# A change to a kernel

A Trainium2 kernel in raw Bass. Each change is traced through the code before it is run; then its result is given, and at the end why.

## The inputs

From the reference program:

~~~python
kernel_name = 'mk_seq_postln_d1_jaxref_r8_20844c'
_drawn_inputs = setup_inputs
def setup_inputs(seed: int=0):
    np.random.seed(seed)
    _w = jnp.asarray
    def _L0_attn_setup():
        import jax, jax.numpy as jnp
        import numpy as np
        HEADS = 16
        SEGS = 8
        def _rotate_half(x):
            x1, x2 = jnp.split(x, 2, axis=-1)
            return jnp.concatenate([-x2, x1], axis=-1)
        def _split_heads(t, h):
            b, n, dim = t.shape
            d = dim // h
            return t.reshape(b, n, h, d).transpose(0, 2, 1, 3).reshape(b * h, n, d)
        def _merge_heads(t, b, h):
            c, n, d = t.shape
            return t.reshape(b, h, n, d).transpose(0, 2, 1, 3).reshape(b, n, h * d)
        key = jax.random.key(seed)
        ks = jax.random.split(key, 5)
        b, n, dim = (2, 512, 128)
        x = jax.random.normal(ks[0], (b, n, dim), dtype=jnp.float32)
        w = lambda k: jax.random.normal(k, (dim, dim), dtype=jnp.float32) * 0.02
        return {'x': x, 'Wq': w(ks[1]), 'Wkv': w(ks[2]), 'Wo': w(ks[3]), 'bo': jnp.zeros((dim,), jnp.float32), 'Wo0': w(ks[4]), 'bo0': jnp.zeros((dim,), jnp.float32)}
    _L0_attn_in = _L0_attn_setup()
    def _L0_ffn_setup():
        import jax, jax.numpy as jnp
        import numpy as np
        B, S, H, F, E = (4, 256, 128, 512, 8)
        key = jax.random.key(seed)
        ks = jax.random.split(key, 8)
        s = 1.0 / np.sqrt(H)
        sf = 1.0 / np.sqrt(F)
        return {'x': jax.random.normal(ks[0], (B, S, H), jnp.float32), 'wr': jax.random.uniform(ks[1], (H, E), jnp.float32, -s, s), 'br': jax.random.uniform(ks[2], (E,), jnp.float32, -s, s), 'w1': jax.random.uniform(ks[3], (E, H, F), jnp.float32, -s, s), 'b1': jax.random.uniform(ks[4], (E, F), jnp.float32, -s, s), 'w2': jax.random.uniform(ks[5], (E, F, H), jnp.float32, -sf, sf), 'b2': jax.random.uniform(ks[6], (E, H), jnp.float32, -sf, sf)}
    _L0_ffn_in = _L0_ffn_setup()
    _d = {'L0_attn_x': _L0_attn_in['x'], 'L0_attn_Wq': _L0_attn_in['Wq'], 'L0_attn_Wkv': _L0_attn_in['Wkv'], 'L0_attn_Wo': _L0_attn_in['Wo'], 'L0_attn_bo': _L0_attn_in['bo'], 'L0_attn_Wo0': _L0_attn_in['Wo0'], 'L0_attn_bo0': _L0_attn_in['bo0'], 'L0_ffn_wr': _L0_ffn_in['wr'], 'L0_ffn_br': _L0_ffn_in['br'], 'L0_ffn_w1': _L0_ffn_in['w1'], 'L0_ffn_b1': _L0_ffn_in['b1'], 'L0_ffn_w2': _L0_ffn_in['w2'], 'L0_ffn_b2': _L0_ffn_in['b2']}
    _x0 = _d['L0_attn_x']
    _d['L0_attn_x'] = jax.random.normal(jax.random.fold_in(jax.random.key(seed), 1), (32, 256, 128), dtype=_x0.dtype)
    del _x0
    return _d
def setup_inputs(seed=0):
    import zlib
    import numpy as np
    out = dict(_drawn_inputs(seed))
    spreads = {'L0_attn_bo': (0.0, 0.1), 'L0_attn_bo0': (0.0, 0.1)}
    factors = {'L0_attn_Wq': 8.0,
     'L0_attn_Wkv': 2.697,
     'L0_attn_Wo': 2.929,
     'L0_attn_Wo0': 5.347,
     'L0_ffn_b1': 3.136}
    for name, (base, spread) in spreads.items():
        noise = np.random.default_rng([zlib.crc32(name.encode()), seed]).standard_normal(out[name].shape)
        drawn = base * np.exp(spread * noise) if base else spread * noise
        out[name] = jnp.asarray(drawn.astype(out[name].dtype))
    for name, factor in factors.items():
        out[name] = (out[name] * factor).astype(out[name].dtype)
    return out
~~~

## The kernel

This version passes the check below. Parts that the changes do not touch are left out, as marked.

~~~python
from contextlib import ExitStack
import numpy as np
import concourse.bass as bass
from concourse import mybir
F32 = mybir.dt.float32
BF16 = mybir.dt.bfloat16
I32 = mybir.dt.int32
ACT = mybir.ActivationFunctionType
ALU = mybir.AluOpType
AX = mybir.AxisListType
P = 128
BATCHES, SEQ, DIM = 32, 256, 128
HEADS, HD = 16, 8
SEG = 32
WIN = 2 * SEG
UNITS = BATCHES * SEQ // P
TOKENS = BATCHES * SEQ
EXPERTS, FF = 8, 512
CH = FF // P
ROW = DIM + 4
REGION = TOKENS + P
TILES = 72
RING = 8
MASKED = -1e30
EPS = 1e-5
SCALE = float(HD) ** -0.5
CF = {}
CB = {}
def _layout(table, widths):
    at = 0
    for name, w in widths:
# ... lines 32 to 38 stand in the diff
    f = np.zeros((P, NF), np.float32)
    b = np.zeros((P, NB), np.float32)
    def put(a, table, name, v):
        lo, hi = table[name]
        a[:, lo:hi] = np.broadcast_to(v, (P, hi - lo))
    p = np.arange(P)
    put(f, CF, "ident", np.eye(P))
    inv_freq = (np.float32(1.0) / np.float32(10000.0) ** (np.arange(0, HD, 2, dtype=np.float32) / np.float32(HD)))
    angle = np.arange(SEQ, dtype=np.float32)[:, None] * inv_freq.astype(np.float32)[None, :]
    angle = np.concatenate([angle, angle], axis=-1).astype(np.float32)
# ... lines 49 to 54 stand in the diff
    heads = np.zeros((P, 2, P), np.float32)
    for n in range(32):
        pair, h = n // HEADS, n % HEADS
        heads[n, pair, h * HD:(h + 1) * HD] = 1.0
    put(f, CF, "heads", heads.reshape(P, -1))
    put(f, CF, "tok", p[:, None] + P * np.arange(4)[None])
    put(f, CF, "rev", 8.0 - np.arange(8)[None])
    put(f, CF, "first", REGION * np.arange(8)[None])
    put(f, CF, "part", p[:, None])
    put(f, CF, "half", -0.5)
    put(f, CF, "upto", 128.0 * np.arange(64)[None])
    e = np.arange(8)
    put(f, CF, "before", (e[None, :] <= e[:, None]).reshape(1, 64))
    put(f, CF, "tile", np.arange(TILES)[None])
    put(b, CB, "ident", np.eye(P))
    mask = np.zeros((P, 2, HEADS, SEG), np.float32)
    block, query = p // SEG % 2, p % SEG
    key = np.arange(SEG)
    causal = (block[:, None] == 1) & (key[None, :] > query[:, None])
    mask += np.where(causal, MASKED, 0.0)[:, None, None, :]
    mask[:SEG, 0] = MASKED
    put(b, CB, "mask", mask.reshape(P, -1))
    pick = np.zeros((4, 32, 2, HEADS, SEG), np.float32)
    for pair in range(2):
        for h in range(HEADS):
            pick[:3, pair * HEADS + h, pair, h] = 1.0
    put(b, CB, "pick", pick.reshape(P, -1))
    put(b, CB, "below", p[:, None] < p[None, :])
    put(b, CB, "ones", 1.0)
    return f, b.astype(mybir.dt.np(BF16))
def layer(nc, x, wq, wkv, wo, bo, wo0, bo0, wr, br, w1, b1, w2, b2, cf, cb, out):
    ctx = ExitStack()
    with ctx:
# ... lines 88 to 91 left out
        def sem(name):
            return ctx.enter_context(nc.semaphore(name))
        routed = nc.dram_tensor("routed_rows", [EXPERTS * REGION + P, ROW], F32).ap()
        x_rows = x.rearrange("b (c p) d -> b p c d", p=P)
        out_rows = out.rearrange("b n d -> (b n) d")
        cf_sb, cb_sb = sb("cf_sb", [P, NF]), sb("cb_sb", [P, NB], BF16)
        wq_sb, wkv_sb, wo_sb, wo0_sb = (sb(n, [P, P]) for n in ("wq_sb", "wkv_sb", "wo_sb", "wo0_sb"))
# ... lines 99 to 101 left out
        w1_sb = sb("w1_sb", [P, EXPERTS * FF])
        w2_sb = sb("w2_sb", [P, EXPERTS * CH * P])
        bias_in = sb("bias_in", [EXPERTS, FF + P])
        bias_rest = sb("bias_rest", [EXPERTS, 2, FF + P])
        bias_part = sb("bias_part", [EXPERTS, 3, FF + P], BF16)
        bias3 = sb("bias3", [3, EXPERTS, FF + P], BF16)
        def cfs(name, rows=P):
            lo, hi = CF[name]
            return cf_sb[0:rows, lo:hi]
        def cbs(name, rows=P):
            lo, hi = CB[name]
            return cb_sb[0:rows, lo:hi]
        ident, ident_b = cfs("ident"), cbs("ident")
# ... lines 115 to 118 left out
        xT = sb("xT", [P, 2, SEQ])
        k_cos, k_sin, q_cos, q_sin = (sb(n, [P, SEQ]) for n in ("k_cos", "k_sin", "q_cos", "q_sin"))
        qT = sb("qT", [P, 2, SEQ])
        kv_win = sb("kv_win", [P, 2, 8, 2, SEG])
        k_own = sb("k_own", [P, 2, HEADS, SEQ])
        V_STEP = 4 * P + 2 * HD
# ... lines 125 to 151 left out
        pad = sb("pad", [P, ROW])
        pad_at, pad_i = sb("pad_at", [P, 8]), sb("pad_i", [P, 8], I32)
# ... lines 154 to 172 left out
        weights_in, experts_in, biases_in, bias_parts_in = sem("weights_in"), sem("experts_in"), sem("biases_in"), sem("bias_parts_in")
        x_loaded = [sem(f"x_loaded{i}") for i in range(2)]
        setup_dve, setup_pool = sem("setup_dve"), sem("setup_pool")
        xT_made, xT_ready = sem("xT_made"), sem("xT_ready")
        k_made, k_turned, k_ready = sem("k_made"), sem("k_turned"), sem("k_ready")
        k_own_ready = [sem(f"k_own_ready{i}") for i in range(2)]
        q_made, q_turned, q_ready = sem("q_made"), sem("q_turned"), sem("q_ready")
        v_made, v_ready = sem("v_made"), sem("v_ready")
        x_bias_ready = sem("x_bias_ready")
        k_own_zero, rot_made, projection_read = (sem(n) for n in ("k_own_zero", "rot_made", "projection_read"))
        scores_made, max_ready, max_turned = sem("scores_made"), sem("max_ready"), sem("max_turned")
        neg_ready, part1_ready, part2_ready, max_parts_ready = (
            sem(n) for n in ("neg_ready", "part1_ready", "part2_ready", "max_parts_ready"))
        shifted, prob_ready, prob_t_ready = sem("shifted"), sem("prob_ready"), sem("prob_t_ready")
        tree_step, key_sum_ready, total_made, inverse_ready, inverse_wide, inverse_copied = (
            sem(n) for n in ("tree_step", "key_sum_ready", "total_made", "inverse_ready", "inverse_wide", "inverse_copied"))
        values_made, headed_ready = sem("values_made"), sem("headed_ready")
        attn_made, resid_ready, stats_ready, mv_ready, veps_ready, inv_ready, rstd_ready = (
            sem(n) for n in ("attn_made", "resid_ready", "stats_ready", "mv_ready", "veps_ready", "inv_ready", "rstd_ready"))
        row_ready, x1T_made, x1T_ready, route_made = sem("row_ready"), sem("x1T_made"), sem("x1T_ready"), sem("route_made")
        score_ready, top_ready, at_top_ready, keyed_ready, ktop_ready, chosen_ready = (
            sem(n) for n in ("score_ready", "top_ready", "at_top_ready", "keyed_ready", "ktop_ready", "chosen_ready"))
        rank_made, place8_ready, place_prod_ready, place_ready, place_i_ready, base_ready = (
            sem(n) for n in ("rank_made", "place8_ready", "place_prod_ready", "place_ready", "place_i_ready", "base_ready"))
# ... lines 197 to 202 stand in the diff
        sum2_ready, stats2_ready, mv2_ready, veps2_ready, rstd2_ready, done_ready, token_ready = (
            sem(n) for n in ("sum2_ready", "stats2_ready", "mv2_ready", "veps2_ready", "rstd2_ready", "done_ready", "token_ready"))
        tile_out = [sem(f"tile_out{i}") for i in range(RING)]
        WEIGHTS = 16 * 11
        def held(eng, count):
            return count if isinstance(count, int) else eng.compute_val(count)
        def settled(eng):
            eng.wait_ge(setup_pool, 1)
        def unit_loop(eng, slot):
            for k in range(12):
                slot(k, k // 4 * 2, k, k, k % 4)
            with eng.Fori(0, (UNITS - 16) // 8) as r:
                for half in range(2):
                    k0, b0 = eng.snap(r * 8 + (12 + 4 * half)), eng.snap(r * 4 + (6 + 2 * half))
                    for j in range(4):
                        slot(k0 + j, b0, 12, UNITS - 5, j)
            for j in range(4):
                k = UNITS - 4 + j
                slot(k, UNITS // 2 - 2, k, k, j)
# ... lines 222 to 233 left out
        def _(sp):
            sp.dma_start(cf_sb[:, :], cf).then_inc(weights_in, 16)
            sp.dma_start(x_in[:, 0], x_rows[0]).then_inc(x_loaded[0], 16)
            sp.dma_start(wq_sb[:, :], wq).then_inc(weights_in, 16)
            sp.dma_start(wkv_sb[:, :], wkv).then_inc(weights_in, 16)
            sp.dma_start(x_in[:, 1], x_rows[1]).then_inc(x_loaded[1], 16)
            sp.dma_start(cb_sb[:, :], cb).then_inc(weights_in, 16)
            sp.dma_start(wo_sb[:, :], wo).then_inc(weights_in, 16)
            sp.dma_start(wo0_sb[:, :], wo0).then_inc(weights_in, 16)
            sp.dma_start(wr_sb[:, :], wr).then_inc(weights_in, 16)
            sp.dma_start(br_sb[:, :], br.partition_broadcast(P)).then_inc(weights_in, 16)
            sp.dma_start(bo_sb[:, 1], bo.partition_broadcast(P)).then_inc(weights_in, 16)
            sp.dma_start(bo_sb[SEG:P, 0], bo.partition_broadcast(P - SEG)).then_inc(weights_in, 16)
            sp.dma_start(bo_sb[0:SEG, 0], bo0.partition_broadcast(SEG)).then_inc(weights_in, 16)
            sp.dma_start(bias_in[:, 0:FF], b1).then_inc(biases_in, 16)
            sp.dma_start(bias_in[:, FF:], b2).then_inc(biases_in, 16)
# ... lines 250 to 259 stand in the diff
                sp.dma_start(x_in[:, par], x_rows[bass.ds(batch, 1)].rearrange("b p c d -> (b p) c d")
                             if not isinstance(batch, int) else x_rows[batch]).then_inc(x_loaded[par], 16)
            def spread_k(batch, par):
                sp.wait_ge(k_ready, batch + 1)
                for h in range(HEADS):
# ... lines 265 to 281 stand in the diff
                    sp.wait_ge(token_ready, t - (RING - 1))
                at = sp.value_load(tile_row_i[0:1, bass.ds(t, 1)], min_val=0, max_val=EXPERTS * REGION)
                sp.dma_start(rows_in[:, j], routed[bass.ds(at, P), :]).then_inc(rows_loaded[j], 16)
            tile_loop(sp, slot)
            for i in range(RING):
                sp.wait_ge(tile_out[i], 16 * (TILES // RING))
        @block.tensor
        def _(pe):
            def turn_x(batch, par):
                pe.wait_ge(x_loaded[par], (batch // 2 + 1) * 16 if isinstance(batch, int) else batch * 8 + (8 if par else 16))
                for c in range(2):
                    mm = pe.transpose(B6[:, c * P:(c + 1) * P], x_in[:, par, c], ident)
                mm.then_inc(xT_made, 1)
            def project(batch, par, w, made):
                pe.wait_ge(xT_ready, batch + 1)
                pe.matmul(B6[:, 0:SEQ], w[:, :], xT[:, par], start=True, stop=True).then_inc(made, 1)
            def turn_v(batch, par):
                pe.wait_ge(k_ready, batch + 1)
                for pair in range(4):
                    mm = pe.transpose(B6[:, pair * P:(pair + 1) * P],
                                      kv_win[:, par, 2 * pair:2 * pair + 2].rearrange("p s b k -> p (s b k)"), ident)
                mm.then_inc(v_made, 1)
            def masks(c):
                for pair in range(2):
                    pe.matmul(S[:, 2 * c + pair], ident_b, mask[:, min(c + pair, 1)], start=True, stop=False, skip_group_check=True)
            def scores(c, par, pair):
                for s2 in range(2):
                    for blk in range(2):
# ... lines 310 to 313 left out
                        mm = pe.matmul(S[quad:quad + 32, 2 * c + pair], qT[:, par, SEG * s:SEG * s + SEG],
                                       k_own[:, par, :, SEG * (s - 1 + blk):SEG * (s + blk)],
# ... lines 316 to 319 left out
                for pair in range(2):
                    mm = pe.matmul(S[:, 2 * c + pair], max_part[:, ring], pick[:, pair], start=False, stop=True,
                                   skip_group_check=True)
                mm.then_inc(shifted, 1)
            def slot(k, b, lo, hi, j):
                c, par = j % 2, j // 2
                nv, nx, nq = b + j // 2 + 1, b + j // 2 + 2, b + (j + 3) // 2
                prep_v = j % 2 == 0 and hi // 2 + 1 < BATCHES
                prep_x = j % 2 == 0 and hi // 2 + 2 < BATCHES
                prep_q = j % 2 == 1 and (hi + 3) // 2 < BATCHES
                pe.wait_ge(max_parts_ready, k + 1)
                shift(c, c)
                if lo >= 1:
                    if lo >= 5 and j % 2:
                        pe.wait_ge(base_ready, b + (j - 1) // 2 - 1)
                    spread_inverse(k - 1)
                if prep_v and lo >= 4:
# ... lines 337 to 342 stand in the diff
                        settled(pe)
                        pe.wait_ge(q_ready, batches)
                        pe.wait_ge(k_own_ready[(j + 1) // 2 % 2], spread)
                    scores((c + 1) % 2, (j + 1) // 2 % 2, 0)
                if lo >= 4 and j % 2 == 0:
                    pe.wait_ge(inverse_copied, k)
                    route(b + j // 2 - 2)
                if prep_x:
                    pe.wait_ge(v_ready, nv + 1)
# ... lines 352 to 359 stand in the diff
                    project(nx, j // 2 % 2, wkv_sb, k_made)
                if hi + 2 < UNITS:
                    pe.wait_ge(prob_ready, k + 1)
                    masks(c)
                if hi + 1 < UNITS:
                    if prep_x or prep_q:
                        pe.wait_ge(projection_read, k + 5)
                    elif prep_v:
                        pe.wait_ge(v_ready, nv + 1)
                    if lo >= 3 and j % 2:
                        turn_rows_of_pair(b + (j + 1) // 2 - 2, (j + 1) % 4)
                    turn_maxima(k + 1, (c + 1) % 2)
                values(k, b, lo, j)
                if lo >= 1:
                    pe.wait_ge(resid_ready, k)
# ... lines 375 to 380 stand in the diff
            def turn_rows_of_pair(m, ring):
                pe.wait_ge(row_ready, 2 * m + 2)
                for i in range(2):
                    mm = pe.transpose(B6[:, P * (i + 1):P * (i + 2)], row[:, ring + i, 0:P], ident)
                mm.then_inc(x1T_made, 1)
            def route(m):
                pe.wait_ge(x1T_ready, m + 1)
                for i in range(2):
                    mm = pe.matmul(B7[:, P + 8 * i:P + 8 * i + 8], x1T[:, i], wr_sb[:, :], start=True, stop=True)
                mm.then_inc(route_made, 1)
            def totals(u):
                pe.wait_ge(key_sum_ready, u + 1)
                pe.matmul(B7[0:32, P:P + WIN], key_sum[:, :], cfs("pairs"), start=True, stop=True).then_inc(total_made, 1)
            def spread_inverse(u):
                pe.wait_ge(inverse_ready, u + 1)
                for pair in range(2):
                    mm = pe.matmul(B7[:, 64 * pair:64 * pair + 64], cfs("heads", 32)[:, pair * P:(pair + 1) * P], inverse[:, :],
                                   start=True, stop=True)
                mm.then_inc(inverse_wide, 1)
            def values(k, b, lo, j):
# ... lines 401 to 408 left out
                for s2 in range(2):
                    rows = slice(64 * s2, 64 * s2 + 64)
                    for pair in range(2):
                        for a in range(2):
                            for g in range(4):
                                v_at = (V_STEP - 2 * HD) * a + P * (2 * c + pair) + 32 * g
# ... lines 415 to 419 left out
            def output(u, c, scored):
# ... lines 421 to 426 left out
                if c == 0:
                    for h in range(2):
                        mm = pe.matmul(B7[0:SEG, 0:P], headed[:, c, h, 0:SEG], wo0_own[:, h], start=(h == 0), stop=(h == 1))
# ... lines 430 to 438 left out
            pe.wait_ge(setup_dve, 1)
            turn_x(0, 0)
            project(0, 0, wkv_sb, k_made)
# ... lines 442 to 444 left out
            project(0, 0, wq_sb, q_made)
            masks(0)
            masks(1)
# ... lines 448 to 450 left out
            project(1, 1, wkv_sb, k_made)
            pe.wait_ge(k_own_ready[0], 16 * HEADS)
# ... lines 453 to 456 left out
            project(1, 1, wq_sb, q_made)
# ... lines 458 to 460 left out
            last = UNITS - 1
            pe.wait_ge(base_ready, UNITS // 2 - 2)
            spread_inverse(last)
            pe.wait_ge(inverse_copied, UNITS)
            output(last, 1, None)
            for m in (UNITS // 2 - 2, UNITS // 2 - 1):
                turn_rows_of_pair(m, m % 2 * 2)
                if m == UNITS // 2 - 2:
                    pe.wait_ge(resid_ready, UNITS)
# ... lines 470 to 474 left out
            def turn_rows(t, r, tlo, j):
# ... lines 476 to 478 left out
                pe.transpose(B6[:, 0:P], rows_in[:, j, 0:P], ident).then_inc(rowsT_made, 1)
            def first_product(t, tlo, j):
                e = pe.value_load(tile_e_i[0:1, bass.ds(t, 1)], min_val=0, max_val=EXPERTS - 1)
# ... lines 482 to 484 left out
                pe.matmul(S[:, j % 2], ones3, b13[:, bass.ds(e * (FF + P), FF)], start=True, stop=False)
                pe.matmul(S[:, j % 2], rowsT[:, j % 2], w1_sb[:, bass.ds(e * FF, FF)], start=False, stop=True).then_inc(hid_made, 1)
            def turn_hidden(t, tlo, j):
# ... lines 488 to 490 left out
                for c in range(CH):
                    mm = pe.transpose(S[:, 2 + j % 2, c * P:(c + 1) * P], hid[:, j % 2, c * P:(c + 1) * P], ident)
                mm.then_inc(hidT_made, 1)
            def second_product(t, tlo, j):
                e = pe.value_load(tile_e_i[0:1, bass.ds(t, 1)], min_val=0, max_val=EXPERTS - 1)
# ... lines 496 to 498 left out
                pe.matmul(O[:, j % 2, 0:P], ones3, b13[:, bass.ds(e * (FF + P) + FF, P)], start=True, stop=False)
                for c in range(CH):
                    mm = pe.matmul(O[:, j % 2, 0:P], hidT[:, j % 2, c * P:(c + 1) * P],
                                   w2_sb[:, bass.ds(e * (CH * P) + c * P, P)], start=False, stop=(c == CH - 1))
                mm.then_inc(y_made, 1)
            b13 = bias3[:, :, :].rearrange("a e n -> a (e n)")
            pe.wait_ge(table_ready, 1)
            pe.wait_ge(bias_parts_in, 48)
            pe.wait_ge(experts_in, 32)
            turn_rows(0, 0, 0, 0)
            pe.wait_ge(rowsT_ready, 1)
            turn_rows(1, 0, 1, 1)
            first_product(0, 0, 0)
            def tile_slot(t, r, lo, hi, j):
                if hi + 2 < TILES:
                    turn_rows(t + 2, r + (j + 2) // RING, lo + 2, (j + 2) % RING)
                if hi + 1 < TILES:
                    first_product(t + 1, lo + 1, (j + 1) % RING)
                if lo >= 1:
                    second_product(t - 1, lo - 1, (j - 1) % RING)
                turn_hidden(t, lo, j)
            tile_loop(pe, tile_slot)
# ... lines 521 to 543 stand in the diff
                    dve.wait_ge(free, batch)
                dve.tensor_tensor(by_sin[:, :], B6[:, 0:SEQ], cfs("sin"), ALU.mult).then_inc(rot_made, 1)
                dve.tensor_tensor(by_cos[:, :], B6[:, 0:SEQ], cfs("cos"), ALU.mult).then_inc(projection_read, 1)
            def swap_halves(by_sin, turned, turns):
                turns = held(dve, turns)
                settled(dve)
                dve.wait_ge(rot_made, turns)
                dve.stream_shuffle(by_sin[:, :], by_sin[:, :], [i ^ (HD // 2) for i in range(32)]).then_inc(turned, 1)
            def row_maximum(u, c):
                dve.wait_ge(scores_made, u + 1)
                dve.tensor_reduce(row_max[:, c], S[:, 2 * c:2 * c + 2].rearrange("p a (g k) -> p (a g) k", k=SEG),
                                  AX.X, ALU.max).then_inc(max_ready, 1)
            def max_parts(k, c):
                dst = max_part[:, c].rearrange("m (s b i) -> m s b i", s=2, b=2)
                def by_segment(a):
                    return a[:, :].rearrange("m (s i) -> m s i", s=2)
                def wide(a):
                    return by_segment(a).unsqueeze(2).to_broadcast([32, 2, 2, SEG])
                dve.wait_ge(max_turned, k + 1)
                dve.tensor_reduce(by_segment(neg_max), B6[0:32, 0:P].rearrange("m (s b i) -> m s i b", s=2, b=2),
                                  AX.X, ALU.max, negate=True).then_inc(neg_ready, 1)
                if not isinstance(k, int) or k >= 2:
                    deviation(k - 2, c)
                dve.wait_ge(neg_ready, k + 1)
                dve.tensor_copy(dst[0:32], wide(neg_max)).then_inc(part1_ready, 1)
                dve.wait_ge(part1_ready, k + 1)
                dve.tensor_tensor(by_segment(rest1), by_segment(neg_max), dst[0:32, :, 0], ALU.subtract)
                dve.tensor_tensor(by_segment(part2), by_segment(neg_max), dst[0:32, :, 0], ALU.subtract).then_inc(part2_ready, 1)
                dve.tensor_tensor(dst[32:64], wide(neg_max), dst[0:32], ALU.subtract)
                dve.wait_ge(part2_ready, k + 1)
                dve.tensor_tensor(dst[64:96], wide(rest1), wide(part2), ALU.subtract).then_inc(max_parts_ready, 1)
            def invert(u):
                dve.wait_ge(total_made, u + 1)
                dve.reciprocal(inverse[:, :], B7[0:32, P:P + WIN]).then_inc(inverse_ready, 1)
            def divide(u, c):
                dve.wait_ge(inverse_copied, u + 1)
                dve.wait_ge(values_made, u + 1)
                dve.tensor_tensor(headed[:, c].rearrange("p h (r s i) -> p s (h r) i", r=2, s=2),
                                  O[:, :, 0:P].rearrange("p s (q i) -> p s q i", i=SEG),
                                  inverse_sb[:, :, :].rearrange("p h (r s i) -> p s (h r) i", r=2, s=2),
                                  ALU.mult).then_inc(headed_ready, 1)
# ... lines 585 to 598 left out
            def key_experts(m):
                dve.wait_ge(at_top_ready, m + 1)
                dve.tensor_tensor(keyed[:, :, :], at_top[:, :, :], both(cfs("rev")), ALU.mult).then_inc(keyed_ready, 1)
# ... lines 602 to 604 left out
            def one_hot(m):
                dve.wait_ge(ktop_ready, m + 1)
                dve.tensor_tensor(chosen[:, :, :], both(cfs("rev")), all8(ktop), ALU.is_equal).then_inc(chosen_ready, 1)
# ... lines 608 to 627 left out
            def pick_places(m):
                dve.wait_ge(place8_ready, m + 1)
                dve.tensor_tensor(place_prod[:, :, :], place8[:, :, :], chosen[:, :, :], ALU.mult).then_inc(place_prod_ready, 1)
# ... lines 631 to 642 left out
            def slot(k, b, lo, hi, j):
                c = j % 2
                o = (c + 1) % 2
                nv, nx, nq = b + j // 2 + 1, b + j // 2 + 2, b + (j + 3) // 2
                prep_v = j % 2 == 0 and hi // 2 + 1 < BATCHES
                prep_x = j % 2 == 0 and hi // 2 + 2 < BATCHES
                prep_q = j % 2 == 1 and (hi + 3) // 2 < BATCHES
# ... lines 650 to 667 left out
                if hi + 1 < UNITS:
# ... lines 669 to 671 left out
                if prep_x:
                    turn(nx, k_made, k_ready, k_cos, k_sin, 2)
                if prep_q:
                    turn(nq, q_made, q_ready, q_cos, q_sin, 2)
                if m is not None:
                    find_top(m)
                if lo >= 1:
                    add_residual.batch = b + (j - 1) // 2
                    add_residual(k - 1, o, (j - 1) % 4)
                if m is not None:
                    key_experts(m)
                if prep_x:
                    swap_halves(k_sin, k_turned, k + 5)
                if prep_q:
                    swap_halves(q_sin, q_turned, k + 5)
                if m is not None:
                    top_key(m)
                if lo >= 1:
                    deviation_parts(k - 1, o)
                if m is not None:
                    one_hot(m)
            turn(0, k_made, k_ready, k_cos, k_sin, 0)
# ... lines 694 to 699 stand in the diff
            turn(1, q_made, q_ready, q_cos, q_sin, 1)
            swap_halves(q_sin, q_turned, 4)
            unit_loop(dve, slot)
            last = UNITS - 1
            def choose_and_place(m):
                for step in (add_score, top_score, find_top, key_experts, top_key, one_hot):
                    step(m)
                add_places(m, m % 2)
                pick_places(m)
                sum_places(m)
                positions.sent = 16 * (m // 2)
                positions(m, m % 2 * 2)
            deviation(last - 1, 0)
            invert(last)
            divide(last, 1)
            add_residual.batch = BATCHES - 1
# ... lines 716 to 721 stand in the diff
            fill = base[:, 1]
            dve.tensor_scalar(pad_at[:, :], fill, cfs("part"), None, ALU.add).then_inc(table_step, 1)
            dve.tensor_tensor(count8[:, :], fill[0:1], cfs("first", 1), ALU.subtract).then_inc(table_step, 1)
            dve.wait_ge(table_step, 2)
            dve.tensor_copy(pad_i[:, :], pad_at[:, :]).then_inc(pad_at_ready, 1)
            dve.tensor_tensor(over[:, :, :], count8[:, :].unsqueeze(2).to_broadcast([1, 8, 64]),
                              cfs("upto", 1).unsqueeze(1).to_broadcast([1, 8, 64]), ALU.is_gt).then_inc(table_step, 1)
            dve.wait_ge(table_step, 3)
            dve.tensor_reduce(tiles8[:, :], over[:, :, :], AX.X, ALU.add).then_inc(table_step, 1)
            dve.wait_ge(table_step, 4)
            dve.tensor_tensor(cum_prod[:, :, :], tiles8[:, :].unsqueeze(1).to_broadcast([1, 8, 8]),
                              cfs("before", 1).rearrange("p (a b) -> p a b", a=8), ALU.mult).then_inc(table_step, 1)
            dve.tensor_scalar(jump8[:, :], tiles8[:, :], -float(P), float(REGION), ALU.mult, ALU.add).then_inc(table_step, 1)
            dve.wait_ge(table_step, 6)
            dve.tensor_reduce(cum8[:, :], cum_prod[:, :, :], AX.X, ALU.add).then_inc(table_step, 1)
            dve.wait_ge(table_step, 7)
            dve.tensor_tensor(past[:, :, :], cfs("tile", 1).unsqueeze(2).to_broadcast([1, TILES, 8]),
                              cum8[:, :].unsqueeze(1).to_broadcast([1, TILES, 8]), ALU.is_ge).then_inc(table_step, 1)
            dve.wait_ge(table_step, 8)
            dve.tensor_tensor(past_jump[:, :, :], past[:, :, :], jump8[:, :].unsqueeze(1).to_broadcast([1, TILES, 8]),
                              ALU.mult).then_inc(table_step, 1)
# ... lines 743 to 745 left out
            dve.tensor_scalar(tile_e_i[:, :], tile_e[:, :], float(EXPERTS - 1), None, ALU.min).then_inc(table_step, 1)
            dve.wait_ge(table_step, 12)
            dve.scalar_tensor_tensor(out=tile_row[:, :], in0=cfs("tile", 1), scalar=float(P), in1=tile_j[:, :],
                                     op0=ALU.mult, op1=ALU.add).then_inc(table_step, 1)
            dve.wait_ge(table_step, 13)
            dve.tensor_scalar(tile_row_i[:, :], tile_row[:, :], float(EXPERTS * REGION), None, ALU.min).then_inc(table_ready, 1)
# ... lines 752 to 765 left out
            def normalise2(t, j):
                dve.wait_ge(rstd2_ready, t + 1)
                dve.tensor_scalar(done_rows[:, j], sum2[:, j % 2], mv2[:, j % 2, 0:1], rstd2[:, j % 2],
                                  ALU.subtract, ALU.mult).then_inc(done_ready, 1)
            def tile_slot(t, r, lo, hi, j):
# ... lines 771 to 780 left out
        def _(act):
            def copy_xT(batch, par):
                act.wait_ge(xT_made, batch + 1)
                act.copy(xT[:, par], B6[:, 0:SEQ]).then_inc(xT_ready, 1)
            def copy_v(batch, par):
                act.wait_ge(v_made, batch + 1)
                act.copy(v_own[:, par].rearrange("p (a x) -> p a x", a=2)[:, :, 0:4 * P]
                         .rearrange("p a (q r) -> p a q r", r=32)[:, :, :, 0:2 * HD],
                         B6[:, :].rearrange("p (q a d) -> p a q d", a=2, d=2 * HD)).then_inc(v_ready, 1)
# ... lines 790 to 793 left out
            def copy_x1T(m, read):
                act.wait_ge(x1T_made, m + 1)
                if read is not None:
                    act.wait_ge(neg_ready, read)
# ... lines 798 to 806 left out
            def slot(k, b, lo, hi, j):
                c = j % 2
                nv, nx, nq = b + j // 2 + 1, b + j // 2 + 2, b + (j + 3) // 2
                prep_v = j % 2 == 0 and hi // 2 + 1 < BATCHES
                prep_x = j % 2 == 0 and hi // 2 + 2 < BATCHES
                prep_q = j % 2 == 1 and (hi + 3) // 2 < BATCHES
# ... lines 813 to 828 left out
            copy_inverse(UNITS - 1)
            normalise(UNITS - 2, 0, 2, 16 * ((UNITS - 2) // 4))
            copy_x1T(UNITS // 2 - 2, None)
            normalise(UNITS - 1, 1, 3, 16 * ((UNITS - 1) // 4))
            copy_x1T(UNITS // 2 - 1, None)
# ... lines 834 to 842 left out
            def tile_slot(t, r, lo, hi, j):
                if hi + 2 < TILES:
                    copy_rows(t + 2, j)
                if hi + 1 < TILES:
# ... lines 847 to 849 left out
        def _(pool):
            nc.gpsimd.memset(kv_win[:, :, 0, 0], 0.0).then_inc(setup_pool, 1)
            nc.gpsimd.memset(v_own[:, :, :], 0.0).then_inc(setup_pool, 1)
            nc.gpsimd.memset(row[:, :, :], 0.0).then_inc(setup_pool, 1)
            nc.gpsimd.memset(pad[:, :], 0.0).then_inc(setup_pool, 1)
            pool.wait_ge(weights_in, WEIGHTS)
            pool.wait_ge(setup_pool, 4)
            for i in range(4):
                nc.gpsimd.tensor_copy(row[:, i, DIM:DIM + 1], cfs("tok")[:, i:i + 1]).then_inc(token_set, 1)
            nc.gpsimd.tensor_scalar(pad[:, DIM:DIM + 1], cfs("part"), 1.0, float(TOKENS), ALU.mult, ALU.add).then_inc(setup_pool, 1)
            pool.wait_ge(setup_pool, 5)
            pool.dma_start(routed[EXPERTS * REGION:EXPERTS * REGION + P, :], pad[:, :]).then_inc(pads_out, 16)
            def add_k(batch, par):
                pool.wait_ge(k_turned, batch + 1)
                by_seg = [a[:, :].rearrange("p (s k) -> p s k", k=SEG) for a in (k_cos, k_sin)]
                nc.gpsimd.tensor_tensor(kv_win[:, par, :, 1], by_seg[0], by_seg[1], ALU.add)
                nc.gpsimd.tensor_tensor(kv_win[:, par, 1:, 0], by_seg[0][:, 0:7], by_seg[1][:, 0:7], ALU.add).then_inc(k_ready, 1)
# ... lines 867 to 874 left out
            def sum_keys(u, c):
                src = prob[:, c].rearrange("p (g k) -> p g k", k=SEG)
                steps = [src, tree[:, :, :], tree2[:, :, :], tree3[:, :, :], tree4[:, :, :]]
                pool.wait_ge(prob_ready, u + 1)
                for n in range(4):
                    w = SEG >> (n + 1)
# ... lines 881 to 883 left out
            def inverse_deviation(u, c):
# ... lines 885 to 887 left out
                nc.gpsimd.tensor_scalar(mean_neg[:, c], mean_var[:, c, 0:1], -1.0, 0.0, ALU.mult, ALU.add)
                nc.gpsimd.tensor_scalar(veps[:, :], mean_var[:, c, 1:2], 1.0, EPS, ALU.mult, ALU.add).then_inc(veps_ready, 1)
                pool.wait_ge(veps_ready, units)
                nc.gpsimd.tensor_tensor(rstd[:, c], veps[:, :], cfs("half"), ALU.pow).then_inc(inv_ready, 1)
                pool.wait_ge(inv_ready, units)
                nc.gpsimd.tensor_tensor(mean_part[:, c], mean_neg[:, c], rstd[:, c], ALU.mult).then_inc(rstd_ready, 1)
            def send(u, m, ring, ulo):
                if ulo >= 4:
# ... lines 896 to 898 left out
                    nc.gpsimd.tensor_scalar(row[:, ring, DIM:DIM + 1], row[:, ring, DIM:DIM + 1], 1.0, 4.0 * P,
                                            ALU.mult, ALU.add).then_inc(token_set, 1)
                units, pairs = held(pool, u + 1), held(pool, m + 1)
                settled(pool)
                pool.wait_ge(token_set, units if ulo >= 4 else 4)
                pool.wait_ge(place_i_ready, pairs)
                pool.wait_ge(row_ready, units)
                nc.gpsimd.indirect_dma_start(out=routed, out_offset=bass.IndirectOffsetOnAxis(ap=place_i[:, ring:ring + 1], axis=0),
                                             in_=row[:, ring], in_offset=None).then_inc(row_out[ring], 16)
            def slot(k, b, lo, hi, j):
                c = j % 2
                nv, nx, nq = b + j // 2 + 1, b + j // 2 + 2, b + (j + 3) // 2
                prep_v = j % 2 == 0 and hi // 2 + 1 < BATCHES
                prep_x = j % 2 == 0 and hi // 2 + 2 < BATCHES
                prep_q = j % 2 == 1 and (hi + 3) // 2 < BATCHES
                if j % 2 and hi + 1 < UNITS:
# ... lines 915 to 919 left out
                if prep_x:
                    add_k(nx, j // 2 % 2)
                if prep_q:
                    add_q(nq, (j + 3) // 2 % 2)
                if lo >= 5:
                    send.sent = (16 * ((k - 5) // 4) if isinstance(k, int) else b * 8 - (32 if j < 1 else 16))
                    send(k - 5, b + (j - 5) // 2, (j - 5) % 4, k - 5 if isinstance(k, int) else 4)
            add_k(0, 0)
            add_q(0, 0)
            add_bias(0, 0, 0)
            add_k(1, 1)
            add_q(1, 1)
            unit_loop(pool, slot)
            last = UNITS - 1
            inverse_deviation(last, 1)
            for u in range(last - 4, UNITS):
# ... lines 936 to 942 stand in the diff
                tiles = held(pool, t + 1)
                settled(pool)
                pool.wait_ge(mv2_ready, tiles)
                nc.gpsimd.tensor_scalar(veps2[:, :], mv2[:, j % 2, 1:2], 1.0, EPS, ALU.mult, ALU.add).then_inc(veps2_ready, 1)
                pool.wait_ge(veps2_ready, tiles)
                nc.gpsimd.tensor_tensor(rstd2[:, j % 2], veps2[:, :], cfs("half"), ALU.pow).then_inc(rstd2_ready, 1)
            def write_out(t, j):
                tiles = held(pool, t + 1)
                settled(pool)
                pool.wait_ge(done_ready, tiles)
                pool.wait_ge(token_ready, tiles)
                nc.gpsimd.indirect_dma_start(out=out_rows, out_offset=bass.IndirectOffsetOnAxis(ap=token_i[:, j:j + 1], axis=0),
                                             in_=done_rows[:, j], in_offset=None, bounds_check=TOKENS - 1,
                                             oob_is_err=False).then_inc(tile_out[j], 16)
            def tile_slot(t, r, lo, hi, j):
                if lo >= 1:
# ... lines 959 to 967 left out
def kernel(**inputs):
# ... lines 969 to 972 left out
    for name in _INS:
        arrays[f"in_{name}"] = np.ascontiguousarray(inputs[name])
# ... lines 975 to 977 left out
    args.append(nc.dram_tensor("out", (BATCHES, SEQ, DIM), F32, kind="ExternalOutput").ap())
# ... lines 979 to 981 left out
~~~

## The check

Each version is built for the chip and then run in the instruction-level simulator with its race detector on. The run must end, and the outputs must be finite and agree with the reference within bounds. A version can fail by a data race, a semaphore race, a deadlock, NaN or inf, wrong values, a read of memory that it has not written, or a refusal by the build. The simulator fills memory that was never written with NaN and refuses most reads of bytes that still belong to an earlier tile. The race detector takes semaphore waits and drains, with what follows from them, as order. Queue order serves between TensorE's matmuls and transposes, except in the row-tile case below; on another engine it does not order a compute instruction's write after an earlier compute instruction's read, whatever the distance. It also counts as data races, when nothing orders them, two engines on one PSUM bank and 32-partition quadrant, reads included; two matmuls from different row tiles of one tiling mode into one bank and quadrant; and two Pool instructions in which different Q7 cores both read or both write the same 16 partitions, the cores being counted from each operand's start partition. A wait on an engine's compute instruction covers its earlier compute instructions. Most reads of SBUF or PSUM bytes last written under another tensor's name are refused, padding included.

## Change 1, to the kernel above

~~~diff
--- before.py
+++ after.py
@@ -32,7 +32,7 @@
         table[name] = (at, at + w)
         at += w
     return at
-NF = _layout(CF, [("ident", P), ("cos", SEQ), ("sin", SEQ), ("own2", 2), ("pairs", WIN), ("heads", 2 * P), ("tok", 4),
+NF = _layout(CF, [("ident", P), ("cos", SEQ), ("sin", SEQ), ("own2", 2), ("own16", HEADS), ("pairs", WIN), ("heads", 2 * P), ("tok", 4),
                   ("rev", 8), ("first", 8), ("part", 1), ("half", 1), ("upto", 64), ("before", 64), ("tile", TILES)])
 NB = _layout(CB, [("ident", P), ("mask", 2 * 512), ("pick", 2 * 512), ("below", P), ("ones", P)])
 def constants():
@@ -49,6 +49,7 @@
     d = p % HD
     put(f, CF, "cos", np.cos(angle)[:, d].T)
     put(f, CF, "sin", (np.sin(angle)[:, d] * np.where(d < HD // 2, 1.0, -1.0)[None, :]).T)
+    put(f, CF, "own16", (p[:, None] // HD == np.arange(HEADS)[None]))
     put(f, CF, "own2", (p[:, None] // HD % 2 == np.arange(2)[None]))
     c = np.arange(WIN)
     put(f, CF, "pairs", (p[:, None] // 64 == c[None] // 32) & (p[:, None] % 32 == c[None] % 32))
@@ -197,6 +198,7 @@
         token_set = sem("token_set")
         row_out = [sem(f"row_out{i}") for i in range(4)]
         table_step, table_ready, pad_at_ready, pads_out = sem("table_step"), sem("table_ready"), sem("pad_at_ready"), sem("pads_out")
+        pads_out_sp = sem("pads_out_sp")
         rows_loaded = [sem(f"rows_loaded{i}") for i in range(RING)]
         rowsT_made, rowsT_ready, hid_made, hid_ready, hidT_made, hidT_ready, y_made = (
             sem(n) for n in ("rowsT_made", "rowsT_ready", "hid_made", "hid_ready", "hidT_made", "hidT_ready", "y_made"))
@@ -250,10 +252,6 @@
             sp.dma_start(w1_sb[:, :].rearrange("p (e f) -> p e f", e=EXPERTS), w1.rearrange("e h f -> h e f")).then_inc(experts_in, 16)
             sp.dma_start(w2_sb[:, :].rearrange("p (e c n) -> p e c n", e=EXPERTS, c=CH),
                          w2.rearrange("e (c p) n -> p e c n", p=P)).then_inc(experts_in, 16)
-            sp.wait_ge(setup_dve, 7)
-            for part in range(3):
-                sp.dma_start(bias3[part:part + 1].rearrange("a e n -> a (e n)"),
-                             bias_part[:, part, :]).then_inc(bias_parts_in, 16)
             def load(batch, par):
                 sp.wait_ge(x_bias_ready, batch - 1)
                 sp.wait_ge(xT_made, batch - 1)
@@ -265,17 +263,26 @@
                     rows = slice(HD * h, HD * h + HD)
                     sp.dma_start(k_own[rows, par, h].rearrange("p (s k) -> p s k", k=SEG), kv_win[rows, par, :, 1]).then_inc(k_own_ready[par], 16)
             sp.wait_ge(k_own_zero, 1)
-            spread_k(0, 0)
             with sp.Fori(1, BATCHES // 2) as r:
                 b0 = sp.snap(r * 2)
                 for par in range(2):
                     load(b0 + par, par)
                     spread_k(b0 + (par - 1), 1 - par)
             spread_k(BATCHES - 1, 1)
+            sp.wait_ge(setup_dve, 7)
+            for part in range(3):
+                sp.dma_start(bias3[part:part + 1].rearrange("a e n -> a (e n)"),
+                             bias_part[:, part, :]).then_inc(bias_parts_in, 16)
+            sp.wait_ge(setup_pool, 5)
+            sp.wait_ge(pad_at_ready, 1)
+            for e in range(EXPERTS // 2, EXPERTS):
+                at = sp.value_load(pad_i[0:1, e:e + 1], min_val=0, max_val=EXPERTS * REGION)
+                sp.dma_start(routed[bass.ds(at, P), :], pad[:, :]).then_inc(pads_out_sp, 16)
             sp.wait_ge(table_ready, 1)
             for i in range(4):
                 sp.wait_ge(row_out[i], 16 * (UNITS // 4))
-            sp.wait_ge(pads_out, 16 * (EXPERTS + 1))
+            sp.wait_ge(pads_out, 16 * (EXPERTS // 2 + 1))
+            sp.wait_ge(pads_out_sp, 16 * (EXPERTS // 2))
             def slot(t, r, lo, hi, j):
                 if lo >= RING:
                     sp.wait_ge(sum2_ready, t - (RING - 1))
@@ -337,6 +344,9 @@
                     pe.wait_ge(x1T_ready, b + j // 2 - 1)
                 if prep_v:
                     turn_v(nv, (j // 2 + 1) % 2)
+                if prep_q:
+                    pe.wait_ge(neg_ready, k + 1)
+                    project(nq, (j + 3) // 2 % 2, wq_sb, q_made)
                 if hi + 1 < UNITS:
                     if j % 2 == 1:
                         batches, spread = held(pe, b + (j + 1) // 2 + 1), held(pe, b * (8 * HEADS) + ((j + 1) // 4 + 1) * (16 * HEADS))
@@ -352,8 +362,6 @@
                     turn_x(nx, j // 2 % 2)
                 if hi + 1 < UNITS:
                     scores((c + 1) % 2, (j + 1) // 2 % 2, 1)
-                if prep_q:
-                    project(nq, (j + 3) // 2 % 2, wq_sb, q_made)
                 if lo >= 1:
                     output(k - 1, (c + 1) % 2, b + j // 2 - 1 if lo >= 4 and j % 2 == 0 else None)
                 if prep_x:
@@ -375,6 +383,8 @@
                 if lo >= 4 and j % 2 == 0:
                     rank(b + j // 2 - 2)
                 totals(k)
+                if hi + 2 < UNITS:
+                    masks(c)
             def turn_maxima(u, c):
                 pe.wait_ge(max_ready, u + 1)
                 pe.transpose(B6[0:32, 0:P], row_max[:, c], ident).then_inc(max_turned, 1)
@@ -521,23 +531,13 @@
             second_product(TILES - 1, TILES - 1, RING - 1)
         @block.vector
         def _(dve):
-            dve.memset(k_own[:, :, :, :].rearrange("p a h n -> p (a h n)"), 0.0).then_inc(k_own_zero, 1)
+            dve.memset(k_own[:, 1].rearrange("p h n -> p (h n)"), 0.0).then_inc(k_own_zero, 1)
             dve.wait_ge(weights_in, WEIGHTS)
             for h in range(2):
                 dve.tensor_scalar(wo_own[:, h], wo_sb[:, :], cfs("own2")[:, h:h + 1], None, ALU.mult)
                 dve.tensor_scalar(wo0_own[:, h], wo0_sb[:, :], cfs("own2")[:, h:h + 1], None, ALU.mult)
             dve.tensor_copy(base[:, 1], cfs("first")).then_inc(setup_dve, 1)
             dve.memset(max_part[:, :, :], 0.0).then_inc(setup_dve, 1)
-            dve.wait_ge(biases_in, 32)
-            dve.tensor_copy(bias_part[:, 0], bias_in[:, :]).then_inc(setup_dve, 1)
-            dve.wait_ge(setup_dve, 3)
-            dve.tensor_tensor(bias_rest[:, 0], bias_in[:, :], bias_part[:, 0], ALU.subtract).then_inc(setup_dve, 1)
-            dve.wait_ge(setup_dve, 4)
-            dve.tensor_copy(bias_part[:, 1], bias_rest[:, 0]).then_inc(setup_dve, 1)
-            dve.wait_ge(setup_dve, 5)
-            dve.tensor_tensor(bias_rest[:, 1], bias_rest[:, 0], bias_part[:, 1], ALU.subtract).then_inc(setup_dve, 1)
-            dve.wait_ge(setup_dve, 6)
-            dve.tensor_copy(bias_part[:, 2], bias_rest[:, 1]).then_inc(setup_dve, 1)
             def turn(batch, made, free, by_cos, by_sin, blo):
                 dve.wait_ge(made, batch + 1)
                 if blo >= 1:
@@ -694,6 +694,11 @@
             swap_halves(k_sin, k_turned, 1)
             turn(0, q_made, q_ready, q_cos, q_sin, 0)
             swap_halves(q_sin, q_turned, 2)
+            dve.wait_ge(k_ready, 1)
+            for h in range(HEADS):
+                ins = dve.tensor_scalar(k_own[:, 0, h].rearrange("p (s k) -> p s k", k=SEG), kv_win[:, 0, :, 1],
+                                        cfs("own16")[:, h:h + 1], None, ALU.mult)
+            ins.then_inc(k_own_ready[0], 16 * HEADS)
             turn(1, k_made, k_ready, k_cos, k_sin, 1)
             swap_halves(k_sin, k_turned, 3)
             row_maximum(0, 0)
@@ -716,6 +721,16 @@
             add_residual(last, 1, 3)
             deviation_parts(last, 1)
             deviation(last, 1)
+            dve.wait_ge(biases_in, 32)
+            dve.tensor_copy(bias_part[:, 0], bias_in[:, :]).then_inc(setup_dve, 1)
+            dve.wait_ge(setup_dve, 3)
+            dve.tensor_tensor(bias_rest[:, 0], bias_in[:, :], bias_part[:, 0], ALU.subtract).then_inc(setup_dve, 1)
+            dve.wait_ge(setup_dve, 4)
+            dve.tensor_copy(bias_part[:, 1], bias_rest[:, 0]).then_inc(setup_dve, 1)
+            dve.wait_ge(setup_dve, 5)
+            dve.tensor_tensor(bias_rest[:, 1], bias_rest[:, 0], bias_part[:, 1], ALU.subtract).then_inc(setup_dve, 1)
+            dve.wait_ge(setup_dve, 6)
+            dve.tensor_copy(bias_part[:, 2], bias_rest[:, 1]).then_inc(setup_dve, 1)
             choose_and_place(UNITS // 2 - 2)
             choose_and_place(UNITS // 2 - 1)
             dve.wait_ge(base_ready, UNITS // 2)
@@ -936,7 +951,7 @@
                 send.sent = 16 * (u // 4)
                 send(u, u // 2, u % 4, u)
             pool.wait_ge(pad_at_ready, 1)
-            for e in range(EXPERTS):
+            for e in range(EXPERTS // 2):
                 nc.gpsimd.indirect_dma_start(out=routed, out_offset=bass.IndirectOffsetOnAxis(ap=pad_i[:, e:e + 1], axis=0),
                                              in_=pad[:, :], in_offset=None).then_inc(pads_out, 16)
             def inverse_deviation2(t, j):
~~~

### Trace

1. The hunks in order.
 - `NF`, `constants()`: new table `own16`, 16 fp32 columns of `cf_sb` (64 bytes per partition).
 - New semaphore `pads_out_sp`.
 - SP: the `bias3` DMAs move behind the batch loop, `spread_k(0, 0)` goes, and SP writes pads for experts 4 to 7. The final waits change to `16 * (EXPERTS // 2 + 1)` and `16 * (EXPERTS // 2)`.
 - PE: `project(nq, ..., wq_sb, q_made)` moves ahead of `scores(..., 0)`, with a wait on `neg_ready`; it writes B6. A second `masks(c)` follows `totals(k)`, on S banks 2c and 2c+1.
 - DVE: the `k_own` memset covers half 1 only; the bias split (`setup_dve` 3 to 7) moves to the tail; 16 `tensor_scalar` ops fill `k_own[:, 0]` and add `16 * HEADS` to `k_own_ready[0]`.
 - Pool: the pad scatter covers experts 0 to 3.

2. `own16`. `p[:, None] // HD == np.arange(HEADS)[None]` is [128, 16], and `put` broadcasts it into 16 columns. `NF` grows with the table. The DVE reads `cfs("own16")[:, h:h + 1]` after `dve.wait_ge(weights_in, WEIGHTS)`, 176 over 11 DMAs. Growth is 64 bytes, so a space sum is skipped.

3. Is `k_own[:, 0]` fully written without its memset? For each h in 0..15 the output is all 128 partitions by 8 segments by 32 keys = 256 columns, so 16 x 256 covers the half. Rows outside head h get a finite key times 0, which is zero. Rows inside get the key, as the DMAs gave. Later `spread_k` DMAs for batches 2, 4, ... rewrite only the diagonal rows, so the zeros last.

4. Its input is `kv_win[:, 0, :, 1]`, written by Pool `add_k(0, 0)`. `dve.wait_ge(k_ready, 1)` is met by the second of its two adds and covers the first. `add_k` needs `k_turned` 1, from `swap_halves(k_sin, k_turned, 1)`, earlier on the DVE: no cycle. The next overwrite is `add_k(2)`, behind `k_turned` 3, which the DVE raises after these reads. Shapes are [P, 8, 32] on both sides, SBUF fp32 with a [P, 1] scalar: legal.

5. Can `k_own_ready[0]` be met by mixed increments? The DVE adds 256. PE waits for `16 * HEADS` = 256 in the prologue. The first DMAs on this semaphore are `spread_k(2, 0)`, behind `k_ready` 3, hence behind the K projection of batch 2 in slot 0, which PE issues after that wait. So 256 comes from the DVE alone; the next level, 512, needs all sixteen later DMAs. PE's formula at j=3, b=0 gives `((3+1)//4+1)*256` = 512, as before.

6. The size and mixture of that increment raise a question. The Trainium skill's overview gives increments of 1 for compute semaphores, and the DMA page asks for a dedicated semaphore that is 0 at its first DMA use. Here a DVE instruction adds 256, and the first DMA finds 256. The arithmetic is sound in every order, but the printed lines do not show how the builder treats it. This stays a residual risk rather than a traced failure.

7. `spread_k(1, 1)` writes half 1 after `sp.wait_ge(k_own_zero, 1)`, and the memset still covers that half. SP's loop at r=1 does `load(2, 0)`, `spread_k(1, 1)`, `load(3, 1)`, `spread_k(2, 0)`; batch 0 alone dropped out. Closed.

8. Moved q projection: is B6 free? It runs in odd slots. Take k=1: slot 0 used B6 for `turn_v`, `turn_x`, the K projection (`projection_read` 5 awaited) and `turn_maxima(1)`. The last is read by the DVE reduction raising `neg_ready` to 2, which PE awaits as k+1. Take k=13: `turn_rows_of_pair` in slot 11 filled B6 columns 128 to 383; slot 12 waits for `x1T_ready` before `turn_v`. Slot 12's later tenants are read as in slot 0. No ACT or DVE read of B6 is open. Last trip k=59, nq=31: the same; k=61 has `(61+3)//2` = 32, so no projection.

9. After it, B6 is next written in the slot by `turn_rows_of_pair` and `turn_maxima(k + 1)`, both behind `projection_read` k+5. xT for nq was made in slot k-1, where `nx` is the same batch.

10. Does an early `q_made` let `add_q(nq)` overwrite `qT` under a reader? At k=1, nq=2 uses half 0, last read by scores of units 0 and 1. Scores of unit 1 are issued in slot 0, ahead of this projection, so `q_made` covers them. Scores of unit 2 use half 1. No cycle either: `neg_ready` k+1 precedes `max_parts_ready` k+1, which PE has already awaited at the slot's top.

11. The repeated `masks(c)`. The old call, after `pe.wait_ge(prob_ready, k + 1)`, remains. Between the two, PE writes B6, O and B7 but no score into banks 2c and 2c+1, since scores for unit k+2 start in slot k+1. With `start=True` the second call overwrites mask by mask: values are unchanged, not doubled. ACT's read of unit k is closed by that same wait, and `row_maximum(k+2)` waits for later scores. PE order covers these writes. Redundant, harmless.

12. Bias split. `setup_dve` reaches 2 early; the tail waits for 3, 4, 5, 6 in order, and SP waits for 7 after its loop. `bias_parts_in` 48 is awaited by PE only after `table_ready`. SP's batch loop does not need the bias split, and the DVE tail does not need SP's later work. The earliest printed PE wait on `setup_dve` is 1; left-out lines could hold others, and nothing printed needs more.

13. Pads from SP. `pad_i[0:1, e]` is the fill of expert e plus partition number 0. The old scatter sent `pad[p]` to fill+p; the new DMA writes rows at..at+127 in the same order. The highest start is 7*8320+8192 = 66432, within the bound, and the block ends inside region 7. `pad` is complete at `setup_pool` 5, and `pad_i` at `pad_at_ready` 1.

14. Do these writes meet others in DRAM? Token rows of expert e lie below its fill; pads lie from fill to fill+127; the static pad block starts at 66560. Actual addresses are disjoint although SP does not await `row_out` first. Reads wait for every `row_out`, `pads_out` 80 (1+4 DMAs) and `pads_out_sp` 64 (4 DMAs). All counts match.

15. No printed line leads to a fault. The riskiest new access is the DVE fill of `k_own[:, 0]`, closed by `dve.wait_ge(k_ready, 1)` before it and PE's `pe.wait_ge(k_own_ready[0], 16 * HEADS)` after it. The doubts left are the 256-sized compute increment and how the detector sees SP's register-addressed pads. The forecast is a pass.

Verdict before the run: it passes the check (chance of passing: 80 in 100).

### Result

The version passed the check.

## Why change 1 passed

A near version deadlocked:

~~~text
DeadlockException: Deadlock detected!
simulate(): machine quiescent with 25 timeline(s) still parked — deadlock:
  core 0 I-153: parked on SemWait { wait: SyncWait { sync_type: semaphore, id: 107, ant_name: Some("setup_pool"), wait_mode: sem_ge_imm, wait_value: Some(6), wait_reg: None }, receive_overhead_ns: 0 }
  core 0 I-2823: parked on SemWait { wait: SyncWait { sync_type: semaphore, id: 174, ant_name: Some("rows_loaded0"), wait_mode: sem_ge_imm, wait_value: Some(16), wait_reg: None }, receive_overhead_ns: 29 }
[cut]
~~~

From that version to this one:

~~~diff
--- before.py
+++ after.py
@@ -199,4 +199,5 @@
         row_out = [sem(f"row_out{i}") for i in range(4)]
         table_step, table_ready, pad_at_ready, pads_out = sem("table_step"), sem("table_ready"), sem("pad_at_ready"), sem("pads_out")
+        pads_out_sp = sem("pads_out_sp")
         rows_loaded = [sem(f"rows_loaded{i}") for i in range(RING)]
         rowsT_made, rowsT_ready, hid_made, hid_ready, hidT_made, hidT_ready, y_made = (
@@ -273,13 +274,14 @@
                 sp.dma_start(bias3[part:part + 1].rearrange("a e n -> a (e n)"),
                              bias_part[:, part, :]).then_inc(bias_parts_in, 16)
-            sp.wait_ge(setup_pool, 6)
+            sp.wait_ge(setup_pool, 5)
             sp.wait_ge(pad_at_ready, 1)
             for e in range(EXPERTS // 2, EXPERTS):
                 at = sp.value_load(pad_i[0:1, e:e + 1], min_val=0, max_val=EXPERTS * REGION)
-                sp.dma_start(routed[bass.ds(at, P), :], pad[:, :]).then_inc(pads_out, 16)
+                sp.dma_start(routed[bass.ds(at, P), :], pad[:, :]).then_inc(pads_out_sp, 16)
             sp.wait_ge(table_ready, 1)
             for i in range(4):
                 sp.wait_ge(row_out[i], 16 * (UNITS // 4))
-            sp.wait_ge(pads_out, 16 * (EXPERTS + 1))
+            sp.wait_ge(pads_out, 16 * (EXPERTS // 2 + 1))
+            sp.wait_ge(pads_out_sp, 16 * (EXPERTS // 2))
             def slot(t, r, lo, hi, j):
                 if lo >= RING:
~~~

SP now writes the pad blocks of four of the eight experts, so it needs `pad` complete, and its DMAs must be counted in the final waits. The easiest break is the threshold `sp.wait_ge(setup_pool, 5)`. The printed code raises `setup_pool` exactly five times: four memsets (`kv_win`, `v_own`, `row`, `pad`) and the `tensor_scalar` that fills the token column of `pad`. The fifth increment is on the last writer of `pad`, so 5 is both reachable and sufficient.

The near version had `sp.wait_ge(setup_pool, 6)`. Its message shows that wait parked at value 6. SP then never reaches its pad DMAs or the row loads, which accounts for the second line, parked on `rows_loaded0` at 16. That tie comes from the code and the message.

The same diff splits the pad count. Pool's one static and four indirect DMAs bring `pads_out` to 80, and SP's four bring `pads_out_sp` to 64, both equal to the waits. The shared total, 144, also equals the sum of the nine DMAs' increments. The near version stopped before SP's pad DMAs, so its run does not show whether two issuing queues on one semaphore would be accepted.

The other new access, the DVE fill of `k_own[:, 0]`, stands behind `dve.wait_ge(k_ready, 1)`, and its 256 lets PE pass `pe.wait_ge(k_own_ready[0], 16 * HEADS)`.

The trace in hindsight. The forecast was right. Step 13 holds the deciding fact, "complete at `setup_pool` 5", though it does not list the five increments; step 14 has the matching counts 80 and 64. Steps 3 to 5 close the DVE fill and steps 8 to 10 the earlier q projection. The result settles the doubts of steps 6 and 15 for this check: the 256-sized DVE increment followed by DMA increments, and SP's register-addressed pads, were both accepted. It settles neither on a chip. Step 12 allowed for `setup_dve` waits in left-out lines; the run shows no such wait that blocks.

To carry over. When an engine newly waits on a setup semaphore, count every increment of it and find which one follows the last write of the buffer; when DMAs are shared between queues, recount each completion total against its wait.
